# A change to a kernel

A Trainium2 kernel in raw Bass. Each change is traced through the code before it is run; then its result is given, and at the end why.

## The inputs

From the reference program:

~~~python
kernel_name = 'mk_flamingo_gated_d1_seqx_r4_4e4fe0'
~~~

The reference program's inputs, by name, type and shape:

~~~text
x: float32 [2, 1024, 256]
ctx_768: float32 [2, 64, 192]
g_xattn: float32 [1]
g_ffn: float32 [1]
L0_xattn_g_x: float32 [256]
L0_xattn_b_x: float32 [256]
L0_xattn_g_c: float32 [192]
L0_xattn_b_c: float32 [192]
L0_xattn_Wq: float32 [256, 1024]
L0_xattn_Wk: float32 [192, 1024]
L0_xattn_Wv: float32 [192, 1024]
L0_xattn_Wo: float32 [1024, 256]
L0_ffn_router_w: float32 [256, 8]
L0_ffn_router_b: float32 [8]
L0_ffn_w1: float32 [8, 256, 512]
L0_ffn_b1: float32 [8, 512]
L0_ffn_w2: float32 [8, 512, 256]
L0_ffn_b2: float32 [8, 256]
L0_ffn_sw1: float32 [2, 256, 512]
L0_ffn_sb1: float32 [2, 512]
L0_ffn_sw2: float32 [2, 512, 256]
L0_ffn_sb2: float32 [2, 256]
~~~

## The kernel

This version passes the check below. Parts that the changes do not touch are left out, as marked.

~~~python
import numpy as np
import concourse.bass as bass
from concourse import mybir
from contextlib import ExitStack
F32 = mybir.dt.float32
# ... lines 6 to 11 stand in the diff
P = 128
BATCH, SEQ, D = 2, 1024, 256
TOK = BATCH * SEQ
NT = TOK // P
TPB = SEQ // P
KD = D // P
# ... lines 18 to 21 left out
E, S, HID = 8, 2, 512
HC = HID // P
SHC = S * HC
TOPK = 2
SLOT_TILES = TOK * TOPK // P + E - 1
SLOTS = SLOT_TILES * P
SUB = 256
TPS = SUB // P
NSUB = TOK // SUB
EARLY = 6
PAIRS = SHC // 2
# ... lines 33 to 35 left out
SCALE = 1.0 / np.sqrt(DH)
BIAS_ROWS = E + S
GROUPS = ((0, 4), (4, 8), (8, NT))
# ... lines 39 to 42 left out
NAME_TILES = (E - 1) * NT + SLOT_TILES
NAME = 3
IN_FLIGHT = 4
COPIES = 3
GAP = 32
def build(nc, x, ctx, g_xattn, g_ffn, g_x, b_x, g_c, b_c, Wq, Wk, Wv, Wo,
          router_w, router_b, w1, b1, w2, b2, sw1, sb1, sw2, sb2, out):
    st = ExitStack()
    with st:
        def sb(name, shape, dt=F32):
            return st.enter_context(nc.sbuf_tensor(name, shape, dt))
        def sem(name):
# ... lines 55 to 61 stand in the diff
        AT_X = 0
        AT_COLS = AT_X + NT * D
        AT_Y = AT_COLS + 2 * KD * SUB
        AT_YT = AT_Y + 2 * KC * INNER
        AT_W = AT_YT + KD * TOK
        AT_SW = AT_W + 2 * W_WORDS
        AT_STEP = AT_SW + 4 * SW_WORDS
        AT_W2 = AT_STEP + 2 * SUB * 2 + 2 * HT_WORDS
        END = AT_W2 + W_WORDS
        AT_W2_HI = AT_YT + EARLY * KD * SUB - W_WORDS
# ... lines 72 to 75 left out
        def at_words(name, shape, word, dt=F32):
            return nc.alloc_sbuf_tensor_at(name, shape, dt, offset=origin + 4 * word)
        def split(name, shape, hi_word, lo_word):
            return (at_words(name + "_hi", shape, hi_word, F32R), at_words(name + "_lo", shape, lo_word, F32R))
        xs_all = at_words("xs_all", [P, NT, D], AT_X)
        no_names = at_words("no_names", [P, NAME_TILES, NAME], AT_COLS)
        assert NAME_TILES * NAME <= 2 * KD * SUB
        yT = at_words("yT", [P, NT, KD, P], AT_YT)
        A_WORDS = BATCH * KD * HJ
        A = split("A", [P, BATCH, KD, HJ], AT_W, AT_W + A_WORDS)
        VW = split("VW", [P, BATCH, NPAIR, D], AT_W + 2 * A_WORDS, AT_W + 3 * A_WORDS)
        w1_raw = at_words("w1_raw", [P, E, KD, HID], AT_W)
        w1_s = split("w1", [P, E, KD, HID], AT_W + W_WORDS, AT_W)
        w2_raw = at_words("w2_raw", [P, E, HC, D], AT_W2)
        w2_s = split("w2", [P, E, HC, D], AT_W2_HI, AT_W2)
        sw_raw = at_words("sw_raw", [P, 2 * SW_WORDS], AT_SW + 2 * SW_WORDS)
# ... lines 92 to 94 left out
        wk_sb = at_words("wk_sb", [P, KC, INNER], AT_Y)
        wv_sb = at_words("wv_sb", [P, KC, INNER], AT_Y + KC * INNER)
        wq_sb = at_words("wq_sb", [P, KD, INNER], AT_YT)
        wo_sb = at_words("wo_sb", [P, NPAIR, D], AT_YT + KD * INNER)
        def row_of(word, specs):
# ... lines 100 to 106 stand in the diff
            ("ctx_sb", [P, CDIM], F32), ("cn", [P, CDIM], F32), ("cnT", [P, KC, P], F32),
            ("kbd", [P, NPAIR, BATCH, P], F32), ("wqT", [P, NPAIR, KD, P], F32)])
        assert end <= AT_W + 4 * A_WORDS
        (Eb0, Eb1, half_sum, zbuf, xn_raw, xn_hi, xn_lo, pt_hi, pt_lo, ybuf, yTb, vbd), scratch = row_of(AT_STEP, [
            ("Eb0", [P, H, CTX], F32), ("Eb1", [P, H, CTX], F32), ("half_sum", [P, H, CTX // 2], F32),
            ("zbuf", [P, 2, D], F32), ("xn_raw", [P, 2, KD, P], F32), ("xn_hi", [P, 2, KD, P], F32R),
# ... lines 113 to 118 stand in the diff
         iota_e, iota_tile, iota_slot, oh, chosen, run_a0, run_a1, run_b0, run_b1, run_e0, run_e1, full_tile, tiles_e,  tot, place, picked, pos_f, passed,
         emap_f, first_row, unused, moved, moved_f, val, idx, prob, dif, ex, den, mv1, ve1, ra, rq, rb, r1, mx, sm, rinv, lg, v8, i8), end = row_of(scratch, [
             ("vec_rows", [NVEC, P], F32), ("cvec_rows", [NCVEC, CK], F32),
             ("b2_rows", [COPIES * GAP, D], F32),
             ("st1", [P, NT, 6], F32), ("ones", [P, P], F32),
             ("before", [P, P], F32),
             ("iota_e_i", [P, E], I32), ("iota_tile_i", [P, NT], I32), ("iota_slot_i", [P, SLOT_TILES], I32),
             ("iota_e", [P, E], F32), ("iota_tile", [P, NT], F32), ("iota_slot", [P, SLOT_TILES], F32),
# ... lines 127 to 132 left out
             ("pos_f", [P, TOPK, NT], F32), ("passed", [P, SLOT_TILES, E - 1], F32), ("emap_f", [P, SLOT_TILES], F32), ("first_row", [P, E], F32), ("unused", [P, E], F32),
             ("moved", [P, SLOT_TILES, E - 1], F32), ("moved_f", [P, SLOT_TILES], F32),
# ... lines 135 to 139 left out
        assert AT_W2 <= scratch and end <= END, (scratch, end, END)
        run_t, run_e = ((run_a0, run_a1), (run_b0, run_b1)), (run_e0, run_e1)
        ohp = picked
        def shared_buffers(name, cols_at, stage_at):
            return (split(name + "_cols", [P, TPS, KD, P], cols_at, cols_at + KD * SUB),
                    at_words(name + "_stage", [P, 2, 2, SUB], stage_at),
                    split(name + "_hT", [P, SHC, SUB], stage_at + 4 * SUB, stage_at + 4 * SUB + HT_WORDS))
        early = shared_buffers("early", AT_COLS, AT_STEP)
        SUB_WORDS = 2 * KD * SUB + 4 * SUB + 2 * HT_WORDS
        late = shared_buffers("late", AT_W + W_WORDS, AT_W + W_WORDS + 2 * KD * SUB)
        final = shared_buffers("final", AT_W + W_WORDS + SUB_WORDS, AT_W2)
# ... lines 151 to 158 stand in the diff
        assert 2 * D == PAIR_WORDS and 2 * KD * P == PAIR_WORDS and HID + HC * P == 4 * SUB
        assert end <= AT_W2
        ident = sb("ident", [P, P])
# ... lines 162 to 165 left out
        b1_col = vec_col[:, NVEC - E * HC:]
        b1_cur = sb("b1_cur", [P, 2, HC])
        rw_sb = sb("rw_sb", [P, KD, E])
        rb_bc = sb("rb_bc", [P, E])
        bias_rows = sb("bias_rows", [COPIES * GAP, D], F32R)
# ... lines 171 to 185 left out
        ld_ctx, ld_cvec, ld_k, ld_v, ld_o, ld_small, ld_gate, ld_b2 = (
            sem(n) for n in ("ld_ctx", "ld_cvec", "ld_k", "ld_v", "ld_o", "ld_small", "ld_gate", "ld_b2"))
        NX, NQ = 4, 2
        ld_q = [sem(f"ld_q{i}") for i in range(NQ)]
        ld_x = [sem(f"ld_x{i}") for i in range(NX)]
        ld_sw, ld_w1, ld_w2 = (sem(n) for n in ("ld_sw", "ld_w1", "ld_w2"))
        consts, consts_a, counters, zeros_ready, names_filled, rows_zeroed, b2_hi, b2_ready = (
            sem(n) for n in ("consts", "consts_a", "counters", "zeros_ready", "names_filled", "rows_zeroed", "b2_hi",
                             "b2_ready"))
        cst_ready, cmv_ready, cve_ready, crc_ready, cn_ready, cnt_psum, cnt_ready = (
            sem(n) for n in ("cst_ready", "cmv_ready", "cve_ready", "crc_ready", "cn_ready", "cnt_psum", "cnt_ready"))
        kv_zeroed, cvec_psum, cvec_ready, vec_psum, vec_ready, kv_psum, kv_ready, wqt_psum, wqt_ready = (
            sem(n) for n in ("kv_zeroed", "cvec_psum", "cvec_ready", "vec_psum", "vec_ready", "kv_psum", "kv_ready",
                             "wqt_psum", "wqt_ready"))
        wqt_act = sem("wqt_act")
        fold_psum, fold_hi, fold_lo, vw_psum, vw_hi, vw_lo = (
            sem(n) for n in ("fold_psum", "fold_hi", "fold_lo", "vw_psum", "vw_hi", "vw_lo"))
        st1_ready, mv1_ready, r1_step, r1_ready, tg_ready, htg_ready = (
            sem(n) for n in ("st1_ready", "mv1_ready", "r1_step", "r1_ready", "tg_ready", "htg_ready"))
        z_ready, zt_psum, xn_raw_ready, xn_hi_ready, xn_ready, s_psum, max_ready, sub_ready, exp_ready = (
            sem(n) for n in ("z_ready", "zt_psum", "xn_raw_ready", "xn_hi_ready", "xn_ready", "s_psum", "max_ready",
                             "sub_ready", "exp_ready"))
        half_ready, sum_ready, rcp_ready, p_ready, pt_psum, pt_hi_ready, pt_lo_ready, o_psum = (
            sem(n) for n in ("half_ready", "sum_ready", "rcp_ready", "p_ready", "pt_psum", "pt_hi_ready", "pt_lo_ready",
                             "o_psum"))
        x1_ready, st2_ready, mv2_ready, ve2_ready, r2_ready, y_ready = (
            sem(n) for n in ("x1_ready", "st2_ready", "mv2_ready", "ve2_ready", "r2_ready", "y_ready"))
        y_kept = [sem(f"y_kept{i}") for i in range(2)]
        yt_psum, yt_ready, l_psum, l_ready, val_ready, idx_ready, top_kept = (
            sem(n) for n in ("yt_psum", "yt_ready", "l_psum", "l_ready", "val_ready", "idx_ready", "top_kept"))
        sw_hi_ready, sw_ready, w1_hi_ready, w1_ready, w2_hi_ready, w2_ready = (
            sem(n) for n in ("sw_hi_ready", "sw_ready", "w1_hi_ready", "w1_ready", "w2_hi_ready", "w2_ready"))
# ... lines 218 to 224 stand in the diff
        names_ready, weights_kept, scattered = sem("names_ready"), sem("weights_kept"), sem("scattered")
        pair_summed, summed = sem("pair_summed"), sem("summed")
        table_loaded = [sem(f"table_loaded{i}") for i in range(IN_FLIGHT)]
        got = [sem(f"got{i}") for i in range(NT // GROUP_OUT)]
        xsl_loaded = [sem(f"xsl_loaded{i}") for i in range(2)]
        xt_psum, xt_hi, xt_lo, b1_ready, h_psum, h_ready, ht_psum, ht_raw, ht_hi, ht_lo, ye_psum, ye_ready = (
            sem(n) for n in ("xt_psum", "xt_hi", "xt_lo", "b1_ready", "h_psum", "h_ready", "ht_psum", "ht_raw", "ht_hi",
                             "ht_lo", "ye_psum", "ye_ready"))
        y_stored = [sem(f"y_stored{i}") for i in range(2)]
        bias_psum = sem("bias_psum")
        out_ready, out_stored = sem("out_ready"), sem("out_stored")
        x_rows = x.rearrange("b (t p) d -> p (b t) d", p=P)
        out_rows = out.rearrange("b (t p) d -> p (b t) d", p=P)
        y_row_tiles = y_rows.rearrange("(t p) d -> t p d", p=P)
        name_tiles = names.rearrange("(s p) c -> s p c", p=P)
        y_tiles = [y_tok[i * TOK:(i + 1) * TOK, :].rearrange("(t p) d -> p t d", p=P) for i in range(TOPK)]
# ... lines 241 to 243 left out
        def peeled(t):
            return isinstance(t, int)
# ... lines 246 to 257 left out
        def attention(eng, step, before={}):
# ... lines 259 to 293 left out
        def routed(eng, step, before={}):
# ... lines 295 to 305 left out
        ACC, LAST_ACC = 6, 2
# ... lines 307 to 310 left out
        def tiles_before(s, par):
            return (s // 2) * 16 if peeled(s) else (s - par) * 8
        @block.sync
        def _(sp):
# ... lines 315 to 335 left out
                sp.dma_start(b2_rows[n * GAP:n * GAP + E, :], b2).then_inc(ld_b2, 16)
                sp.dma_start(b2_rows[n * GAP + E:n * GAP + BIAS_ROWS, :], sb2).then_inc(ld_b2, 16)
# ... lines 338 to 345 stand in the diff
            sp.dma_start(w1_raw[:, :, :, :], w1.rearrange("e (k p) n -> p e k n", p=P)).then_inc(ld_w1, 16)
            for t in range(NT - 4, NT):
                keep_y(t)
            sp.wait_ge(routed_all, 1)
            sp.wait_ge(pos_ready, TOPK * len(RANKED))
            sp.wait_ge(names_filled, 16)
# ... lines 352 to 357 stand in the diff
                    sp.wait_ge(xt_psum, s - IN_FLIGHT + 1)
                sp.load(regs[n], name_tile[0:1, s:s + 1])
# ... lines 360 to 365 stand in the diff
            for g in GROUPS_OUT:
                for i in range(TOPK):
                    sp.dma_start(y_got[i][:, group(g), :], y_tiles[i][:, group(g), :]).then_inc(got[g], 16)
            def store_late(c):
                for t in range(c * TPS, (c + 1) * TPS):
                    sp.wait_ge(out_ready, t - EARLY * TPS + 1)
                    sp.dma_start(out_rows[:, t, :], xs_all[:, t, :]).then_inc(out_stored, 16)
            for n, g in enumerate(GROUPS_OUT[1:]):
                sp.wait_ge(summed, n + 2)
                sp.dma_start(out_rows[:, group(g), :], xs_all[:, group(g), :]).then_inc(out_stored, 16)
                if n == 0:
                    store_late(EARLY)
            store_late(LAST)
            sp.wait_ge(out_stored, 16 * (len(GROUPS_OUT) - 1 + NT - EARLY * TPS))
        @block.gpsimd
        def _(pool):
# ... lines 382 to 396 left out
            nc.gpsimd.iota(iota_slot_i[:, :], [[1, SLOT_TILES]], base=0, channel_multiplier=0).then_inc(counters, 1)
# ... lines 398 to 407 left out
            def twice_first(n_group):
                first, end = GROUPS[n_group]
                g, n = slice(first, end), n_group * 6
                pool.wait_ge(mv1_ready, end)
# ... lines 412 to 416 left out
            def twice_last(n_group):
                first, end = GROUPS[n_group]
# ... lines 419 to 476 left out
            cols_h, cols_l = early[0]
# ... lines 478 to 482 left out
            def name(first, end):
                for n, k, t in turns[first:end]:
# ... lines 485 to 493 left out
                pool.wait_ge(sh_hi, 2 + (n - NAMED_FIRST) // NAMED_PACE)
                name(n, n + NAMED_PACE)
# ... lines 496 to 502 stand in the diff
            def scatter(s):
                pool.wait_ge(ye_ready, s + 1)
                nc.gpsimd.indirect_dma_start(y_tok, bass.IndirectOffsetOnAxis(ap=table[:, s, 1:2].bitcast(I32), axis=0),
                                             ysl[:, s % 2, :], None).then_inc(y_stored[s % 2], 16)
# ... lines 507 to 513 stand in the diff
                if s + 2 < SLOT_TILES:
                    gather(s + 2)
                if s >= 3:
                    scatter(s - 3)
            for s in range(SLOT_TILES - 3, SLOT_TILES):
                scatter(s)
        @block.scalar
        def _(act):
# ... lines 522 to 526 left out
            for v, n in ((sb1.rearrange("s (m p) -> (s m) p", p=P), SHC), (g_x.rearrange("(k p) -> k p", p=P), KD),
                         (b_x.rearrange("(k p) -> k p", p=P), KD), (b1.rearrange("e (m p) -> (e m) p", p=P), E * HC)):
# ... lines 529 to 532 left out
            nc.scalar.activation(cvec_col[:, :], bank[0][0:CK, 2 * P:2 * P + NCVEC], ACT.Copy).then_inc(cvec_ready, 1)
            act.wait_ge(cvec_ready, 1)
            for k in range(KC):
                nc.scalar.activation(cnT[0:CK, k, :], bank[0][0:CK, k * P:(k + 1) * P], ACT.Identity,
                                     bias=bc_col[:, k:k + 1], scale=gc_col[:, k:k + 1]).then_inc(cnt_ready, 1)
            def blocks(dst, n, src, scale):
# ... lines 539 to 541 left out
                for a in range(2):
                    rows = slice(a * DH, (a + 1) * DH)
                    nc.scalar.activation(dst[rows, g * 4:(g + 1) * 4, :, a * CTX:(a + 1) * CTX], src[rows],
                                         ACT.Copy, scale=float(scale)).then_inc(kv_ready, 1)
# ... lines 546 to 554 left out
            nc.scalar.activation(vec_col[:, :], bank[VEC_BANK][:, 0:NVEC], ACT.Copy).then_inc(vec_ready, 1)
# ... lines 556 to 567 left out
            def values_out(pieces):
                for n in pieces:
                    b, c = VW_ORDER[n]
                    act.wait_ge(vw_psum, n + 1)
                    nc.scalar.activation(VW[0][:, b, c:c + 2, :],
                                         bank[VW_BANKS[n]].rearrange("p (c n) -> p c n", c=2),
                                         ACT.Copy).then_inc(vw_hi, 1)
# ... lines 575 to 577 left out
            def step(i, par, has, fixed):
# ... lines 579 to 595 left out
                if has(i + 3):
# ... lines 597 to 599 left out
                    for k in range(KD):
                        last = nc.scalar.activation(xn_raw[:, q, k, :], bank[0][:, k * P:(k + 1) * P], ACT.Identity,
                                                    bias=bx_col[:, k:k + 1], scale=gx_col[:, k:k + 1])
                    last.then_inc(xn_raw_ready, 1)
                    act.wait_ge(xn_raw_ready, i + 4)
                    nc.scalar.activation(xn_hi[:, q, :, :], xn_raw[:, q, :, :], ACT.Copy).then_inc(xn_hi_ready, 1)
                if has(i - 3):
                    act.wait_ge(idx_ready, i - 2)
                    nc.scalar.activation(val[:, at(i - 3), :].rearrange("p a k -> p (a k)"), v8[:, q, 0:TOPK], ACT.Copy
                                         ).then_inc(top_kept, 1)
                    nc.scalar.activation(idx[:, at(i - 3), :].rearrange("p a k -> p (a k)"), i8[:, q, 0:TOPK], ACT.Copy
                                         ).then_inc(top_kept, 1)
                if fixed == NT - 1:
                    shared(0, early, range(0, 1))
                if has(i - 1):
                    act.wait_ge(yt_psum, i)
                    if fixed is None or i >= 3:
                        act.wait_ge(l_psum, i - 2)
                    src = bank[7][:, 0:D].rearrange("p (k n) -> p k n", k=KD)
# ... lines 619 to 624 stand in the diff
                    nc.scalar.activation(sw_s[0][:, piece], sw_raw[:, piece], ACT.Copy).then_inc(sw_hi_ready, 1)
            def columns(c, buffers):
                nc.scalar.activation(buffers[0][0][:, :, :, :], yT[:, bass.ds(c * TPS, TPS), :, :], ACT.Copy
                                     ).then_inc(cols_hi, 1)
            def w1_copy(e):
                if e == 0:
                    act.wait_ge(ld_w1, 16)
                nc.scalar.activation(w1_s[0][:, e, :, :], w1_raw[:, e, :, :], ACT.Copy).then_inc(w1_hi_ready, 1)
            W2_FREE = {1: 0, 2: 0, 3: 0, 4: 0, 5: 2, 6: 4, 7: 6, 0: 6}
            def w2_copy(e):
# ... lines 635 to 638 left out
                nc.scalar.activation(w2_s[0][:, e, :, :], w2_raw[:, e, :, :], ACT.Copy).then_inc(w2_hi_ready, 1)
            def shared(c, buffers, pairs=range(PAIRS), copies=(), ahead=None):
                _, stage, (hT_h, _) = buffers
                for j in pairs:
                    act.wait_ge(sh_psum, c * PAIRS + (j + 1))
                    if j == PAIRS - 1 and ahead:
                        ahead()
                    if not (peeled(c) and (c in (0, LAST) and j < 2)):
                        act.wait_ge(sh_lo, c * PAIRS + (j - 1))
                    for u in range(2):
                        last = nc.scalar.activation(stage[:, j % 2, u, :], bank[2 + j][:, u * SUB:(u + 1) * SUB], ACT.Gelu,
                                                    bias=sb1_col[:, 2 * j + u:2 * j + u + 1])
                    last.then_inc(sh_raw, 1)
                    act.wait_ge(sh_raw, c * PAIRS + (j + 1))
                    nc.scalar.activation(hT_h[:, 2 * j:2 * j + 2, :], stage[:, j % 2, :, :], ACT.Copy).then_inc(sh_hi, 1)
# ... lines 654 to 666 left out
            def first_columns():
                act.wait_ge(yt_ready, TPS)
                act.wait_ge(names_filled, 16)
                columns(0, early)
            attention(act, step, {-3: fold_all_out, -2: values_blocks,
                                  NT - 3: exponent_and_columns, NT - 1: warm_gelu,
                                  NT: lambda: shared(0, early, range(1, 2)),
                                  NT + 1: lambda: shared(0, early, range(2, PAIRS))})
            act.wait_ge(yt_ready, NT)
            columns(1, early)
# ... lines 677 to 682 left out
            for c in range(1, EARLY):
                shared(c, early, copies=copies(c), ahead=(lambda: columns(c + 1, early)) if c + 1 < EARLY else None)
# ... lines 685 to 691 stand in the diff
                if not peeled(s) or s >= 2:
                    act.wait_ge(y_stored[par], tiles_before(s, par))
                nc.scalar.activation(ysl[:, par, :], bank[6 + par][:, 0:D], ACT.Identity,
                                     scale=table[:, at(s), 2:3].rearrange("p a c -> p (a c)")).then_inc(ye_ready, 1)
            def step(s, par, u):
                if not peeled(s) or s + 1 < SLOT_TILES:
                    turned(s + 1, 1 - par)
                else:
                    act.wait_ge(h_psum, SLOT_TILES)
                    columns(EARLY, late)
                if not peeled(s) or s >= 2:
# ... lines 703 to 705 left out
                if not peeled(s) or s >= 1:
                    act.wait_ge(ht_lo, s)
                for m in range(HC):
                    last = nc.scalar.activation(hr[:, m, :], bank[4 + par][:, m * P:(m + 1) * P], ACT.Gelu,
                                                bias=b1_cur[:, par, m:m + 1])
# ... lines 711 to 717 stand in the diff
            columns(LAST, final)
            output(SLOT_TILES - 1, (SLOT_TILES - 1) % 2)
            shared(EARLY, late)
            shared(LAST, final)
        @block.tensor
        def _(pe):
            pe.wait_ge(consts, 2)
            def warm(times):
                for n in range(times):
                    nc.tensor.transpose(bank[VEC_BANK][:, 0:P], ident[:, :], ident[:, :])
            warm(WARM)
            def context():
                pe.wait_ge(ld_cvec, 32)
                nc.tensor.transpose(bank[0][0:CK, 2 * P:2 * P + NCVEC], cvec_rows[:, :], ident[0:NCVEC, 0:NCVEC]
                                    ).then_inc(cvec_psum, 1)
                pe.wait_ge(cn_ready, 1)
                for k in range(KC):
                    last = nc.tensor.transpose(bank[0][0:CK, k * P:(k + 1) * P], cn[:, k * CK:(k + 1) * CK], ident[:, :])
# ... lines 736 to 758 left out
            nc.tensor.transpose(bank[VEC_BANK][:, 0:NVEC], vec_rows[:, :], ident[0:NVEC, 0:NVEC]).then_inc(vec_psum, 1)
# ... lines 760 to 798 left out
            def step(i, par, has, fixed):
# ... lines 800 to 876 left out
                if has(i - 1):
                    pe.wait_ge(y_ready, i)
# ... lines 879 to 883 left out
            def hidden(c, buffers, pairs=range(PAIRS)):
                (cols_h, cols_l), _, _ = buffers
                pe.wait_ge(cols_ready, c + 1)
                for j in pairs:
                    if not peeled(c) or c >= 1:
                        pe.wait_ge(sh_raw, (c - 1) * PAIRS + (j + 1))
                    for u in range(2):
                        s, hc = (2 * j + u) // HC, (2 * j + u) % HC
# ... lines 892 to 899 left out
            def bias_columns(c, steps=1):
                pe.wait_ge(comb_ready, turn_of(c) + 1)
                for n in range(steps):
                    for t in range(TPS):
                        last = nc.tensor.transpose(bank[0][0:COPIES * GAP, n * SUB + t * P:n * SUB + (t + 1) * P],
                                                   comb_cur[:, n, t, :], ident[:, :])
                last.then_inc(ct_psum, 1)
            def later_biases(c):
                pe.wait_ge(cur_ready, turn_of(c) + 1)
                for t in range(TPS):
# ... lines 910 to 916 stand in the diff
                        for m in (2 * j, 2 * j + 1):
                            for w_part in w_parts:
                                last = nc.tensor.matmul(bank[acc + t][:, 0:D], h_part[:, m, t * P:(t + 1) * P],
                                                        w_part[:, m, :],
                                                        start=start and m == 2 * j and w_part is w_parts[0],
                                                        stop=stop and m == 2 * j + 1)
                        if stop:
                            last.then_inc(acc_psum, 1)
                    return last
                turn, slot = bias or (c, 0)
                if acc == ACC:
                    pe.wait_ge(acc_free, c * TPS + TPS)
# ... lines 929 to 936 stand in the diff
                            nc.tensor.matmul(bank[acc + t][:, 0:D], bias_w[:, slot, t * P:(t + 1) * P], bias_rows[:, :],
                                             start=False, stop=False)
                        if with_later:
                            later_biases(c)
# ... lines 941 to 948 stand in the diff
                fold(0)
                fold(1)
# ... lines 951 to 959 left out
            def hidden_first(n):
                pe.wait_ge(rank_read, 1)
                pe.wait_ge(sw_ready, SW_PIECES)
                hidden(0, early, FIRST_PAIRS[n])
            attention(pe, step, {-3: fold_all, -2: value_heads, -1: values,
                                 LOOP1 + 2: first_counts,
                                 **{NT - 1 + n: lambda n=n: hidden_first(n) for n in range(len(FIRST_PAIRS))}})
            project(0, early, with_bias=False)
# ... lines 968 to 989 stand in the diff
                    pe.wait_ge(ye_ready, s - 1)
                n, e = 0, expert(u)
                for h_part, w_part in ((hr_hi, w2_s[0]), (hr_hi, w2_s[1]), (hr_lo, w2_s[0])):
                    for m in range(HC):
                        last = nc.tensor.matmul(bank[6 + par][:, 0:D], h_part[:, par, m, :],
                                                w_part[:, at(e), m, :].rearrange("p e n -> p (e n)"),
                                                start=(n == 0), stop=(n == 3 * HC - 1))
                        n += 1
                last.then_inc(ye_psum, 1)
            def step(s, par, u):
                pe.wait_ge(xt_lo, s + 1)
                if not peeled(s) or s >= 2:
                    pe.wait_ge(h_ready, s - 1)
                n, e = 0, expert(u)
                for x_part, w_part in ((xsT_hi, w1_s[0]), (xsT_hi, w1_s[1]), (xsT_lo, w1_s[0])):
# ... lines 1005 to 1007 left out
                                                start=(n == 0), stop=(n == 3 * KD - 1))
                        n += 1
# ... lines 1010 to 1016 stand in the diff
                        pe.wait_ge(acc_free, EARLY * TPS + 2)
                    give(s - 2, par, u - 2)
                pe.wait_ge(h_ready, s + 1)
                if not peeled(s) or s >= 2:
                    pe.wait_ge(ht_raw, s - 1)
                for m in range(HC):
                    last = nc.tensor.transpose(bank[4 + par][:, m * P:(m + 1) * P], hs[:, m * P:(m + 1) * P], ident[:, :])
# ... lines 1024 to 1030 stand in the diff
            give(SLOT_TILES - 2, SLOT_TILES % 2, SLOT_TILES - 2)
            hidden(EARLY, late, range(0, 1))
            give(SLOT_TILES - 1, (SLOT_TILES - 1) % 2, SLOT_TILES - 1)
            hidden(EARLY, late, range(1, PAIRS))
            bias_columns(EARLY, 2)
            hidden(LAST, final)
            pe.wait_ge(ye_ready, SLOT_TILES)
            project(EARLY, late)
            pe.wait_ge(sh_raw, LAST * PAIRS + TPS)
            project(LAST, final, acc=LAST_ACC, bias=(EARLY, 1))
        @block.vector
        def _(dve):
# ... lines 1043 to 1052 left out
            def rank_tables():
                for r in (*run_t[0], *run_t[1], *run_e):
                    nc.vector.memset(r[:, :, :] if len(r.shape) == 3 else r[:, :], 0.0).then_inc(tables_ready, 1)
# ... lines 1056 to 1060 left out
                nc.vector.tensor_scalar(first_row[:, :], iota_e[:, :], float(TOK), None, ALU.mult).then_inc(tables_ready, 1)
# ... lines 1062 to 1106 left out
            def step(i, par, has, fixed):
# ... lines 1108 to 1139 left out
                if fixed == NT - 2:
                    read_counts(0, bank[2][:, 0:COUNTS], bank[2][:, COUNTS:2 * COUNTS])
                if fixed == -1:
# ... lines 1143 to 1149 left out
                if fixed == -1:
                    values_rest(range(VW_FIRST, len(VW_ORDER)))
                    dve.wait_ge(tg_ready, 1)
                if has(i - 1):
# ... lines 1154 to 1160 stand in the diff
                if has(i + 2):
                    alone()
# ... lines 1163 to 1165 left out
                if has(i - 2):
                    if fixed is None or i >= 4:
# ... lines 1168 to 1173 left out
                if has(i + 2):
                    dve.wait_ge(max_ready, i + 3)
                    if fixed is None or i >= 0:
# ... lines 1177 to 1195 left out
            def hidden_rest(c, j, buffers):
                _, stage, (hT_h, hT_l) = buffers
                dve.wait_ge(sh_hi, c * PAIRS + (j + 1))
                pair = slice(2 * j, 2 * j + 2)
                nc.vector.tensor_tensor(hT_l[:, pair, :], stage[:, j % 2, :, :], hT_h[:, pair, :].bitcast(F32),
                                        ALU.subtract).then_inc(sh_lo, 1)
# ... lines 1202 to 1339 left out
            def hidden_rests(c, buffers, with_later=False, rests=(), ahead=None):
                for j in range(PAIRS):
# ... lines 1342 to 1344 left out
                    if j == PAIRS - 2 and ahead:
                        columns_rest(ahead, buffers)
                    if j < len(rests):
                        rests[j]()
                if with_later:
# ... lines 1350 to 1357 left out
            hidden_rests(SPLIT, early, rests=rests(SPLIT), ahead=SPLIT + 1)
            for c in range(DELAY, DELAY + len(LATER)):
                bias_weights(c, c - DELAY)
                add_step(c - 1)
                hidden_rests(c, early, with_later=True, rests=rests(c), ahead=c + 1)
            bias_weights(EARLY - 1)
# ... lines 1364 to 1372 stand in the diff
                nc.vector.tensor_tensor(hr_lo[:, par, :, :], hr[:, :, :], hr_hi[:, par, :, :].bitcast(F32), ALU.subtract
                                        ).then_inc(ht_lo, 1)
            def step(s, par, u):
                if not peeled(s) or s >= 2:
                    dve.wait_ge(ht_raw, s - 1)
                nc.vector.tensor_copy(b1_cur[:, par, :], b1_col[:, bass.ds(expert(u) * HC, HC)]).then_inc(b1_ready, 1)
                dve.wait_ge(h_psum, s + 1)
                nc.vector.tensor_copy(hs[:, :], bank[2 + par][:, :]).then_inc(h_ready, 1)
                if not peeled(s) or s + 1 < SLOT_TILES:
                    fetch(s + 1, u + 1)
# ... lines 1383 to 1393 stand in the diff
            hidden_left(SLOT_TILES - 1, (SLOT_TILES - 1) % 2)
            def add_got(n):
# ... lines 1396 to 1402 left out
            def add_last(c, acc):
                for t in range(TPS):
                    dve.wait_ge(acc_psum, c * TPS + (t + 1))
                    nc.vector.scalar_tensor_tensor(xs_all[:, c * TPS + t, :], bank[acc + t][:, 0:D], half_tg[:, 0:1],
                                                   xs_all[:, c * TPS + t, :], ALU.mult, ALU.add).then_inc(out_ready, 1)
            columns_rest(LAST, final)
            hidden_rests(EARLY, late)
# ... lines 1410 to 1434 left out
~~~

## The check

Each version is built for the chip and then run in the instruction-level simulator with its race detector on. The run must end, and the outputs must be finite and agree with the reference within bounds. A version can fail by a data race, a semaphore race, a deadlock, NaN or inf, wrong values, a read of memory that it has not written, or a refusal by the build. The simulator fills memory that was never written with NaN and refuses most reads of bytes that still belong to an earlier tile. The race detector takes semaphore waits and drains, with what follows from them, as order. Queue order serves between TensorE's matmuls and transposes, except in the row-tile case below; on another engine it does not order a compute instruction's write after an earlier compute instruction's read, whatever the distance. It also counts as data races, when nothing orders them, two engines on one PSUM bank and 32-partition quadrant, reads included; two matmuls from different row tiles of one tiling mode into one bank and quadrant; and two Pool instructions in which different Q7 cores both read or both write the same 16 partitions, the cores being counted from each operand's start partition. A wait on an engine's compute instruction covers its earlier compute instructions. Most reads of SBUF or PSUM bytes last written under another tensor's name are refused, padding included.

## Change 1, to the kernel above

~~~diff
--- before.py
+++ after.py
@@ -6,6 +6,7 @@
 F32R = mybir.dt.float32r
 I32 = mybir.dt.int32
 U32 = mybir.dt.uint32
+U16 = mybir.dt.uint16
 ALU = mybir.AluOpType
 ACT = mybir.ActivationFunctionType
 AX = mybir.AxisListType
@@ -55,7 +56,7 @@
             return st.enter_context(nc.semaphore(name))
         psum = st.enter_context(nc.psum_tensor("psum", [P, 8 * BANK], F32))
         bank = [psum[:, i * BANK:(i + 1) * BANK] for i in range(8)]
-        y_rows = nc.dram_tensor("y_rows", [TOK, D], F32, kind="Internal").ap()
+        y_rows = nc.dram_tensor("y_rows", [TOK, 2 * D], U16, kind="Internal").ap()
         names = nc.dram_tensor("names", [NAME_TILES * P, NAME], F32, kind="Internal").ap()
         y_tok = nc.dram_tensor("y_tok", [TOPK * TOK + NAME_TILES * P, D], F32, kind="Internal").ap()
         HT_WORDS, W_WORDS, SW_WORDS = SHC * SUB, E * HC * D, S * KD * HID
@@ -100,7 +101,7 @@
             got = []
             for name, shape, dt in specs:
                 got.append(at_words(name, shape, word, dt))
-                word += int(np.prod(shape[1:]))
+                word += int(np.prod(shape[1:])) // (2 if dt == U16 else 1)
                 word = -(-word // 8) * 8
             return got, word
         (ctx_sb, cn, cnT, kbd, wqT), end = row_of(AT_W + 2 * A_WORDS, [
@@ -113,6 +114,7 @@
             ("xn_lo", [P, 2, KD, P], F32R), ("pt_hi", [P, NPAIR, P], F32R), ("pt_lo", [P, NPAIR, P], F32R),
             ("ybuf", [P, 2, D], F32), ("yTb", [P, 2, KD, P], F32), ("vbd", [P, NPAIR, BATCH, P], F32)])
         Eb = (Eb0, Eb1)
+        y_planes = at_words("y_planes", [P, 2, 2 * D], AT_Y, U16)
         NVEC, NCVEC = SHC + 2 * KD + E * HC, 2 * KC
         PADT, PADE = RANK_TILES // 2, E // 2
         (vec_rows, cvec_rows, b2_rows, st1, ones, before, iota_e_i, iota_tile_i, iota_slot_i,
@@ -151,8 +153,8 @@
         y_got = [at_words(f"y_got{i}", [P, NT, D], AT_W + i * NT * D) for i in range(2)]
         assert 2 * NT * D <= W_WORDS and SUB_WORDS + 2 * KD * SUB <= W_WORDS
         assert 4 * SUB + 2 * HT_WORDS <= W_WORDS
-        (hs, hr, xsl, xsT_hi, xsT_lo, ysl, hr_hi, hr_lo), end = row_of(AT_STEP, [
-            ("hs", [P, HID], F32), ("hr", [P, HC, P], F32), ("xsl", [P, 2, D], F32),
+        (hs, hr, xsl, xsT_planes, xsT, xsT_hi, xsT_lo, ysl, hr_hi, hr_lo), end = row_of(AT_STEP, [
+            ("hs", [P, HID], F32), ("hr", [P, HC, P], F32), ("xsl", [P, 2, 2 * D], U16), ("xsT_planes", [P, 2, KD, P], U16), ("xsT", [P, KD, P], F32),
             ("xsT_hi", [P, KD, P], F32R), ("xsT_lo", [P, KD, P], F32R), ("ysl", [P, 2, D], F32),
             ("hr_hi", [P, 2, HC, P], F32R), ("hr_lo", [P, 2, HC, P], F32R)])
         PAIR_WORDS = 2 * SUB
@@ -218,7 +220,8 @@
         tables_ready, rank_read, runs_ready = sem("tables_ready"), sem("rank_read"), sem("runs_ready")
         route, chosen_ready, count_psum, dif_ready, ex_ready, pos_ready, routed_all = (
             sem(n) for n in ("route", "chosen_ready", "count_psum", "dif_ready", "ex_ready", "pos_ready", "routed_all"))
-        first_pair_used = sem("first_pair_used")
+        pairs_used, y_split = sem("pairs_used"), sem("y_split")
+        xsl_turned = [sem(f"xsl_turned{i}") for i in range(2)]
         cols_hi, cols_ready, comb_ready, ct_psum, bias_hi, cur_ready, sh_psum, sh_raw, sh_hi, sh_lo, acc_psum, acc_free = (
             sem(n) for n in ("cols_hi", "cols_ready", "comb_ready", "ct_psum", "bias_hi", "cur_ready", "sh_psum", "sh_raw",
                              "sh_hi", "sh_lo", "acc_psum", "acc_free"))
@@ -338,8 +341,8 @@
             sp.wait_ge(zeros_ready, 3)
             sp.dma_start(names.rearrange("(p j) c -> p j c", p=P), no_names[:, :, :]).then_inc(names_filled, 16)
             def keep_y(t):
-                sp.wait_ge(y_ready, t + 1)
-                sp.dma_start(y_row_tiles[t], ybuf[:, t % 2, :]).then_inc(y_kept[t % 2], 16)
+                sp.wait_ge(y_split, t + 1)
+                sp.dma_start(y_row_tiles[t], y_planes[:, t % 2, :]).then_inc(y_kept[t % 2], 16)
             for t in range(NT - 4):
                 keep_y(t)
             sp.wait_ge(s_psum, NT)
@@ -352,6 +355,15 @@
             sp.dma_start(w2_raw[:, :, :, :], w2.rearrange("e (m p) n -> p e m n", p=P)).then_inc(ld_w2, 16)
             sp.wait_ge(scattered, 16 * TOPK * NT)
             regs = [sp.alloc_register(f"names{n}") for n in range(IN_FLIGHT)]
+            def turn(s):
+                if s == 0:
+                    sp.wait_ge(pairs_used, 2)
+                    sp.wait_ge(sh_lo, (EARLY - 1) * PAIRS + 2)
+                sp.wait_ge(xsl_loaded[s % 2], 16 * (s // 2 + 1))
+                if s >= 1:
+                    sp.wait_ge(xt_psum, s)
+                sp.dma_start_transpose(xsT_planes[:, :, :, :].rearrange("p h k n -> p (h k) n"),
+                                       xsl[:, s % 2, :]).then_inc(xsl_turned[s % 2], 16)
             for s in range(SLOT_TILES):
                 n = s % IN_FLIGHT
                 if s >= IN_FLIGHT:
@@ -360,6 +372,10 @@
                 row = sp.snap(regs[n], min_val=0, max_val=NAME_TILES - 1)
                 sp.dma_start(table[:, s, :], name_tiles[at(row)].rearrange("a p c -> p (a c)")
                              ).then_inc(table_loaded[n], 16)
+                if s >= IN_FLIGHT - 1:
+                    turn(s - (IN_FLIGHT - 1))
+            for s in range(SLOT_TILES - (IN_FLIGHT - 1), SLOT_TILES):
+                turn(s)
             sp.wait_ge(ye_psum, SLOT_TILES)
             sp.wait_ge(y_stored[0], 16 * ((SLOT_TILES + 1) // 2))
             sp.wait_ge(y_stored[1], 16 * (SLOT_TILES // 2))
@@ -496,7 +512,7 @@
             def gather(s):
                 pool.wait_ge(table_loaded[s % IN_FLIGHT], 16 * (s // IN_FLIGHT + 1))
                 if s >= 2:
-                    pool.wait_ge(xt_psum, s - 1)
+                    pool.wait_ge(xsl_turned[s % 2], 16 * (s // 2))
                 nc.gpsimd.indirect_dma_start(xsl[:, s % 2, :], None, y_rows,
                                              bass.IndirectOffsetOnAxis(ap=table[:, s, 0:1].bitcast(I32), axis=0)
                                              ).then_inc(xsl_loaded[s % 2], 16)
@@ -507,7 +523,7 @@
             for kept in y_kept:
                 pool.wait_ge(kept, 16 * NT // 2)
             pool.wait_ge(sh_lo, (EARLY - 1) * PAIRS + 1)
-            pool.wait_ge(first_pair_used, 1)
+            pool.wait_ge(pairs_used, 1)
             gather(0)
             gather(1)
             for s in range(SLOT_TILES):
@@ -619,6 +635,11 @@
                     nc.scalar.activation(yTb[:, q, :, :], src, ACT.Copy)
                     nc.scalar.activation(yT[:, at(i - 1), :, :].rearrange("p a k n -> p (a k) n"), src, ACT.Copy
                                          ).then_inc(yt_ready, 1)
+                    if fixed is None or i >= 3:
+                        act.wait_ge(y_kept[q], tiles_before(i - 1, q))
+                    nc.scalar.activation(y_planes[:, q, :].rearrange("p (h d) -> p h d", h=2),
+                                         ybuf[:, q, :].bitcast(U16).rearrange("p (d h) -> p h d", h=2), ACT.Copy
+                                         ).then_inc(y_split, 1)
                 if fixed is None:
                     act.wait_ge(ld_sw, 32)
                     piece = bass.ds((i - LOOP0) * SW_PIECE, SW_PIECE)
@@ -685,7 +706,9 @@
             w2_copy(0)
             def turned(s, par):
                 act.wait_ge(xt_psum, s + 1)
-                nc.scalar.activation(xsT_hi[:, :, :], bank[par][:, 0:D].rearrange("p (k n) -> p k n", k=KD), ACT.Copy
+                if not peeled(s) or s >= 1:
+                    act.wait_ge(h_psum, s)
+                nc.scalar.activation(xsT_hi[:, :, :], xsT[:, :, :], ACT.Copy
                                      ).then_inc(xt_hi, 1)
             def output(s, par):
                 act.wait_ge(ye_psum, s + 1)
@@ -711,7 +734,8 @@
                 last.then_inc(ht_raw, 1)
                 act.wait_ge(ht_raw, s + 1)
                 nc.scalar.activation(hr_hi[:, par, :, :], hr[:, :, :], ACT.Copy).then_inc(ht_hi, 1)
-            act.wait_ge(sh_lo, (EARLY - 1) * PAIRS + 2)
+            act.wait_ge(sh_lo, (EARLY - 1) * PAIRS + 3)
+            act.wait_ge(pairs_used, 3)
             turned(0, 0)
             routed(act, step)
             output(SLOT_TILES - 2, SLOT_TILES % 2)
@@ -910,7 +934,7 @@
                     last = nc.tensor.matmul(bank[1][:, t * D:(t + 1) * D], bias_w[:, 1, t * P:(t + 1) * P],
                                             bias_rows[:, :], start=True, stop=True)
                 last.then_inc(bias_psum, 1)
-            def project(c, buffers, with_bias=True, with_later=False, middle=None, acc=ACC, bias=None):
+            def project(c, buffers, with_bias=True, with_later=False, signal=False, acc=ACC, bias=None):
                 _, _, (hT_h, hT_l) = buffers
                 def products(j, h_part, w_parts, start=False, stop=False):
                     for t in range(TPS):
@@ -929,8 +953,8 @@
                 for j in range(PAIRS):
                     pe.wait_ge(sh_hi, c * PAIRS + (j + 1))
                     used = products(j, hT_h, sw2_s, start=(j == 0))
-                    if j == 0 and middle:
-                        used.then_inc(first_pair_used, 1)
+                    if j < 3 and signal:
+                        used.then_inc(pairs_used, 1)
                     if j == 1 and with_bias:
                         pe.wait_ge(cur_ready, turn_of(turn) + 1)
                         for t in range(TPS):
@@ -941,8 +965,6 @@
                     if j >= 1:
                         pe.wait_ge(sh_lo, c * PAIRS + j)
                         products(j - 1, hT_l, sw2_s[0:1])
-                if middle:
-                    middle()
                 pe.wait_ge(sh_lo, c * PAIRS + PAIRS)
                 products(PAIRS - 1, hT_l, sw2_s[0:1], stop=True)
             def fold_all():
@@ -968,22 +990,15 @@
             count_choices(1, bank[0][:, 0:COUNTS], bank[1][:, 0:COUNTS])
             hidden(1, early)
             project(1, early, with_bias=False)
-            def shared_step(c, buffers, with_later=False, middle=None):
+            def shared_step(c, buffers, with_later=False, signal=False):
                 hidden(c, buffers, HALVES[0])
                 bias_columns(c, 2 if with_later else 1)
                 hidden(c, buffers, HALVES[1])
-                project(c, buffers, with_later=with_later, middle=middle)
+                project(c, buffers, with_later=with_later, signal=signal)
             pe.wait_ge(b2_ready, 1)
             shared_step(SPLIT, early)
             with pe.Fori(DELAY, DELAY + len(LATER)) as c:
                 shared_step(c, early, with_later=True)
-            def turn(s, par):
-                pe.wait_ge(xsl_loaded[par], tiles_before(s, par) + 16)
-                if not peeled(s) or s >= 2:
-                    pe.wait_ge(xt_lo, s - 1)
-                for k in range(KD):
-                    last = nc.tensor.transpose(bank[par][:, k * P:(k + 1) * P], xsl[:, par, k * P:(k + 1) * P], ident[:, :])
-                last.then_inc(xt_psum, 1)
             def give(s, par, u):
                 pe.wait_ge(ht_lo, s + 1)
                 if not peeled(s) or s >= 2:
@@ -1010,7 +1025,6 @@
                 last.then_inc(h_psum, 1)
                 if not peeled(s) or s + 1 < SLOT_TILES:
                     fetch(s + 1, u + 1)
-                    turn(s + 1, 1 - par)
                 if not peeled(s) or s >= 2:
                     if peeled(s) and s == 2:
                         pe.wait_ge(w2_ready, E)
@@ -1024,7 +1038,7 @@
                 last.then_inc(ht_psum, 1)
             expert, fetch = experts(pe)
             fetch(0, 0)
-            shared_step(EARLY - 1, early, middle=lambda: turn(0, 0))
+            shared_step(EARLY - 1, early, signal=True)
             pe.wait_ge(w1_ready, E)
             pe.wait_ge(sh_raw, EARLY * PAIRS)
             routed(pe, step)
@@ -1154,7 +1168,7 @@
                     dve.wait_ge(r2_ready, i)
                     if fixed is None or i >= 3:
                         dve.wait_ge(yt_psum, i - 2)
-                        dve.wait_ge(y_kept[q], tiles_before(i - 1, q))
+                        dve.wait_ge(y_split, i - 2)
                     row = xs_all[:, at(i - 1), :].rearrange("p a d -> p (a d)")
                     nc.vector.tensor_scalar(ybuf[:, q, :], row, mv2[:, q, 0:1], r2[:, q:q + 1], ALU.subtract, ALU.mult
                                             ).then_inc(y_ready, 1)
@@ -1364,9 +1378,15 @@
             add_step(EARLY - 2)
             hidden_rests(EARLY - 1, early, rests=rests(EARLY - 1))
             bias_weights(EARLY, LAST)
+            def words(s, par):
+                if not peeled(s) or s >= 1:
+                    dve.wait_ge(xt_lo, s)
+                dve.wait_ge(xsl_turned[par], tiles_before(s, par) + 16)
+                nc.vector.tensor_copy(xsT[:, :, :].rearrange("p k n -> p (k n)").bitcast(U16).rearrange("p (k n h) -> p h k n", k=KD, h=2), xsT_planes[:, :, :, :]
+                                      ).then_inc(xt_psum, 1)
             def turned(s, par):
                 dve.wait_ge(xt_hi, s + 1)
-                nc.vector.tensor_tensor(xsT_lo[:, :, :], bank[par][:, 0:D].rearrange("p (k n) -> p k n", k=KD),
+                nc.vector.tensor_tensor(xsT_lo[:, :, :], xsT[:, :, :],
                                         xsT_hi[:, :, :].bitcast(F32), ALU.subtract).then_inc(xt_lo, 1)
             def hidden_left(s, par):
                 dve.wait_ge(ht_hi, s + 1)
@@ -1383,11 +1403,15 @@
                     turned(s + 1, 1 - par)
                 if not peeled(s) or s >= 1:
                     hidden_left(s - 1, 1 - par)
+                if not peeled(s) or s + 2 < SLOT_TILES:
+                    words(s + 2, par)
                 if peeled(s) and s + 1 == SLOT_TILES:
                     columns_rest(EARLY, late)
             expert, fetch = experts(dve)
             fetch(0, 0)
+            words(0, 0)
             turned(0, 0)
+            words(1, 1)
             w2_rest(7)
             add_step(EARLY - 1)
             routed(dve, step, {1: lambda: w2_rest(0)})
~~~

### Trace

1. Hunks in order.
- `U16` is added. `y_rows` becomes [2048, 512] U16, which is 1024 bytes a row as before.
- `row_of` halves words for U16. `y_planes` [P,2,512] U16 is placed at `AT_Y` over `wk_sb`.
- The routed row is rebuilt: `xsl` as U16, new `xsT_planes` and `xsT`, later tensors moved.
- `first_pair_used` becomes `pairs_used`. `y_split` and two `xsl_turned` are new.
- SP: `keep_y` stores planes, and `turn(s)` does a DMA transpose. Pool: `gather` waits on `xsl_turned`.
- ACT: plane split, and `turned` reads `xsT` in SBUF. PE: `turn` and `middle` go, and `signal` comes.
- DVE: the wait on `y_kept` becomes `y_split`, `words(s)` is added, and `turned` reads `xsT`.

2. Space. From `AT_STEP`, in words: hs 0-512, hr 512-1024, xsl 1024-1536, xsT_planes 1536-1792, xsT 1792-2048, xsT_hi 2048-2304, xsT_lo 2304-2560, ysl 2560-3072, hr_hi 3072-4096, hr_lo 4096-5120. `AT_W2 - AT_STEP` is 1024 + 2*2048 = 5120. `assert end <= AT_W2` holds with equality, and every start is a multiple of 8 words, so 32-byte alignment is kept.

3. Are the bytes of the early `hT` free when the routed phase first writes them? hT_hi is 1024-3072 in pairs of 512 words, and hT_lo is 3072-5120. For chunk 5:
- xsl is pair 0. Pool waits `sh_lo` 21 and `pairs_used` 1.
- xsT_planes is in pair 1. SP waits `pairs_used` 2 and `sh_lo` 22.
- xsT is in pair 1. DVE writes it after `xsl_turned[0]` 16, which carries those waits.
- xsT_hi is in pair 2. ACT waits `sh_lo` 23 and `pairs_used` 3. xsT_lo follows through `xt_hi`.
- ysl is pair 3. `output(0)` waits `ye_psum` 1, which PE gives after `project` waited `sh_lo` 24 and read pair 3.
- hr_hi and hr_lo lie on hT_lo. They follow `ht_psum` 1, issued after all of `project` on PE.
`products(j, hT_h, sw2_s)` is the only PE read of a hi pair, and `used.then_inc` sits on its last matmul. All are closed.

4. Data layout. The ACT split writes plane h, element d from half-word 2d+h. The transpose of [128 rows, 512] gives block c = h*2+k, with out[p,c,n] = in[n, c*128+p], which is plane h of y[n, k*128+p]. `words` writes half-word (k,n,h) of `xsT`. The halves rejoin in the right order. ACT and DVE compute in fp32, and uint16 values are exact below 2^24. The transpose is issued from SP, in 2-byte elements, to SBUF, with 128 partitions, a multiple of 16, as the Trainium skill's DMA page demands. The only transposing stream shown is SP's. The skill does not say how the builder treats the three-dimensional output.

5. Attention loop, ybuf. Can DVE overwrite `ybuf[q]` before ACT has split it? At step i DVE writes tile i-1 and waits `y_split` i-2, which is tile i-3, the previous user of the slot. At i=3 that is 1, tile 0. PE's read is held by `yt_psum`. ACT's own read follows `yt_psum` i, and PE waited `y_ready` i before it. Closed.

6. `y_planes[q]` reuse. Tile 2 (i=3) waits `y_kept[0]` `(2//2)*16` = 16. Tile 15 (i=16) waits `y_kept[1]` 112, so tile 13 is stored. `keep_y(t)` waits `y_split` t+1. Can SP stall between tiles 11 and 12? It waits `s_psum` 16. ACT first needs tile 12 stored at i=15, while DVE consumes scores of tile 15 at i=13 (`max_ready, i + 3`). No cycle.

7. Who owned `AT_Y` before and who owns it afterwards? Before: `wk_sb`, read by early PE matmuls. ACT's first split follows `yt_psum` 1, a later PE instruction, and a wait on that covers earlier ones. Afterwards: `w2_s[0]` starts at `AT_YT + 3072 - 8192`, so it runs over `AT_Y`, and `W2_FREE` gives several experts 0. ACT itself waits `y_kept` only to 112, so could `w2_copy` overwrite planes of tiles 14 and 15 under their store? The printed SP order issues the w2 load after `keep_y` with no `y_kept` wait, and DMA issue order is not completion order. The body of `w2_copy` and its other waits are left out.

8. Continuing step 7: the old `ybuf` stores needed the same final order. `ybuf` follows Eb0 to pt_lo in the `AT_STEP` row, bytes that either early `hT` or the w2 load rewrites before `w2_copy`. Something must therefore order the last two stores ahead of that rewrite. `w2_copy` uses loaded weights, so the inherited order likely reaches it. This rests on an inference, and no printed line contradicts it.

9. Routed start. SP issues tables 0..3 and then turn(0), after `xsl_loaded[0]` 16. DVE words(0) waits `xsl_turned[0]` 16 and gives `xt_psum` 1. SP s=4 waits `xt_psum` 1, loads table 4 and does turn(1). ACT turned(0) waits `xt_psum` 1 and gives `xt_hi` 1. DVE turned(0) gives `xt_lo` 1. words(1) waits `xt_lo` 1 and `xsl_turned[1]` 16. PE step 0 goes on `xt_lo` 1. DVE step 0 does turned(1), then words(2), which needs turn(2) at SP s=5 (waits `xt_psum` 2) and gather(2), which needs `xsl_turned[0]` 16. It progresses.

10. Middle trip, s=10. Pool's scatter(k) stands behind gather(k+5), which needs turn(k+3) and so words(k+2), in DVE step k. ACT needs `y_stored` of tile k only for output(k+2), later than that. For s=10, gather(12) waits `xsl_turned[0]` 96, which is turns 0,2,..,10. words(12) waits (12-0)*8+16 = 112, which is seven turns. Both counts agree.

11. Reuse in steady state.
- `xsT`: words(s) waits `xt_lo` s, so DVE's read of tile s-1 and ACT's (through `xt_hi`) are done.
- `xsT_planes`: turn(s) waits `xt_psum` s.
- `xsT_hi`: ACT turned(s) waits `h_psum` s. PE's product of tile s-1 is finished, and PE waited `xt_lo` s, so DVE's read is done too. This replaces what PE's removed `turn` gave.
- DVE turned(s) reads its own `xsT` behind `xt_hi`, and ACT waited `xt_psum` for that.
- Each `xsl_turned[par]` has one transpose in flight, as turn(s+2) needs words(s+1).
- `table_loaded[n]`: SP waits `xt_psum` s-3, so gather(s-4) has consumed its count.

12. End. SLOT_TILES is 4096/128+7 = 39. SP's tail turns 36..38. Peeled steps 37 and 38 skip words through `s + 2 < SLOT_TILES`. If the register loop covered s=37, words(39) would wait `xsl_turned[1]` 320, while 19 odd turns give 304, and DVE would hang. The bounds in `routed` are left out, so this stays a risk, not a finding.

13. Removed PSUM use: banks 0 and 1 lose both writer and readers together, so no wait is orphaned. `middle` has no remaining caller.

14. Weighing. No printed line gives a fault. The riskiest new access is the DMA transpose into `xsT_planes`, closed by `sp.wait_ge(pairs_used, 2)`, `sh_lo` 22 and `xt_psum` s. What is left is the unprinted loop end (a hang) and the w2 overwrite of `y_planes` (a race). A pass is expected.

Verdict before the run: it passes the check (chance of passing: 70 in 100).

### Result

The version passed the check. It also gave the right result on a Trainium2 chip.

## Why change 1 passed

A near version produced NaN or inf:

~~~text
NonfiniteError: y_planes_86 has 69 nan elements, 0.2105712890625%
~~~

From that version to this one (the hunks that bear on the fault; 2 others are left out):

~~~diff
--- before.py
+++ after.py
@@ -57,5 +57,5 @@
         psum = st.enter_context(nc.psum_tensor("psum", [P, 8 * BANK], F32))
         bank = [psum[:, i * BANK:(i + 1) * BANK] for i in range(8)]
-        y_rows = nc.dram_tensor("y_rows", [TOK, D], F32, kind="Internal").ap()
+        y_rows = nc.dram_tensor("y_rows", [TOK, 2 * D], U16, kind="Internal").ap()
         names = nc.dram_tensor("names", [NAME_TILES * P, NAME], F32, kind="Internal").ap()
         y_tok = nc.dram_tensor("y_tok", [TOPK * TOK + NAME_TILES * P, D], F32, kind="Internal").ap()
@@ -115,5 +115,5 @@
             ("ybuf", [P, 2, D], F32), ("yTb", [P, 2, KD, P], F32), ("vbd", [P, NPAIR, BATCH, P], F32)])
         Eb = (Eb0, Eb1)
-        y_planes = at_words("y_planes", [P, 2, D], AT_Y)
+        y_planes = at_words("y_planes", [P, 2, 2 * D], AT_Y, U16)
         NVEC, NCVEC = SHC + 2 * KD + E * HC, 2 * KC
         PADT, PADE = RANK_TILES // 2, E // 2
@@ -155,5 +155,5 @@
         assert 4 * SUB + 2 * HT_WORDS <= W_WORDS
         (hs, hr, xsl, xsT_planes, xsT, xsT_hi, xsT_lo, ysl, hr_hi, hr_lo), end = row_of(AT_STEP, [
-            ("hs", [P, HID], F32), ("hr", [P, HC, P], F32), ("xsl", [P, 2, D], F32), ("xsT_planes", [P, 2, KD, P], U16), ("xsT", [P, KD, P], F32),
+            ("hs", [P, HID], F32), ("hr", [P, HC, P], F32), ("xsl", [P, 2, 2 * D], U16), ("xsT_planes", [P, 2, KD, P], U16), ("xsT", [P, KD, P], F32),
             ("xsT_hi", [P, KD, P], F32R), ("xsT_lo", [P, KD, P], F32R), ("ysl", [P, 2, D], F32),
             ("hr_hi", [P, 2, HC, P], F32R), ("hr_lo", [P, 2, HC, P], F32R)])
@@ -638,5 +638,5 @@
                     if fixed is None or i >= 3:
                         act.wait_ge(y_kept[q], tiles_before(i - 1, q))
-                    nc.scalar.activation(y_planes[:, q, :].bitcast(U16).rearrange("p (h d) -> p h d", h=2),
+                    nc.scalar.activation(y_planes[:, q, :].rearrange("p (h d) -> p h d", h=2),
                                          ybuf[:, q, :].bitcast(U16).rearrange("p (d h) -> p h d", h=2), ACT.Copy
                                          ).then_inc(y_split, 1)
~~~

The easiest break is the type under which the split halves are stored. ACT writes plane 0 from the low half-words of `ybuf` and plane 1 from the high ones. Read as fp32, a word of plane 0 joins the low halves of two neighbouring values, which are arbitrary bits and can have an all-ones exponent.

The near version declared `y_planes` as `[P, 2, D]` F32 and wrote it through `.bitcast(U16)`. Its message names `y_planes_86` with 69 NaN elements, 0.2105712890625%. That is 69 of 32768 = 128 × 256, one fp32 slot. Random exponent bits in plane 0's 16384 words would give about 64, so the count fits. The instruction is not named; the fp32 read `y_planes[:, t % 2, :]` in `keep_y` is likely.

In this version `y_planes = at_words("y_planes", [P, 2, 2 * D], AT_Y, U16)`, `y_rows` and `xsl` are all U16, so no access shown takes the halves for floats until `words` has rejoined them in `xsT`. The deciding rule, that an access's elements are tested for finiteness under the type it reads them as (here the declared F32), is inferred from the message. The plain fp32 copy would only move bits, so harm on a chip from that typing is unlikely, but not run.

The trace in hindsight. The forecast was right. Step 4 came nearest: it showed that the halves rejoin in order and that uint16 values are exact in fp32. No step asked what a plane's bits mean if typed F32, the near version's fault. Steps 2, 3, 6 and 10 to 12 recount correctly: 5120 words, `sh_lo` 21 to 23, `y_kept` 112, `xsl_turned` 96 and 112, 39 tiles, 320 against 304. Step 7's overlap at `AT_Y` rests on `KC` and `INNER`, which are left out; step 8 guesses the order that reaches `w2_copy`; step 12 leaves the bounds of `routed` open. The pass settles the hang doubt and shows no race under the checker. It also settles that the builder takes the transpose output.

To carry over. When fp32 data is split into 16-bit planes for a DMA transpose, check that each buffer and DRAM tensor holding the planes is read as U16, by its declaration or through `.bitcast(U16)`, since in an F32 read the checker can take joined halves as NaN.
